# A change to a kernel

A Trainium2 kernel in Tile for eight cores. Each change is traced through the code before it is run; then its result is given, and at the end why.

## The inputs

From the reference program:

~~~python
kernel_name = 'mk_adaln_ffn_d1_seqx_r4_ca6032'
~~~

The reference program's inputs, by name, type and shape, before any split over the cores:

~~~text
x: bfloat16 [8, 512, 256]
cond_256: bfloat16 [8, 64]
L0_cond_q_right: bfloat16 [4, 64]
L0_cond_spectral_gate: bfloat16 [1, 1, 1, 64]
L0_ffn_W_in: bfloat16 [256, 256]
L0_ffn_b_in: bfloat16 [256]
L0_ffn_W_gate: bfloat16 [256, 8]
L0_ffn_b_gate: bfloat16 [8]
L0_ffn_W1: bfloat16 [8, 256, 1024]
L0_ffn_b1: bfloat16 [8, 1024]
L0_ffn_W2: bfloat16 [8, 1024, 256]
L0_ffn_b2: bfloat16 [8, 256]
L0_ffn_W_out: bfloat16 [256, 256]
L0_ffn_b_out: bfloat16 [256]
~~~

## The kernel

This version passes the check below. Lines that stand in the diff are not repeated here, as marked.

~~~python
import concourse.bass as bass
import concourse.tile as tile
from concourse import mybir
BF = mybir.dt.bfloat16
F16 = mybir.dt.float16
F32 = mybir.dt.float32
I32 = mybir.dt.int32
# ... lines 8 to 19 stand in the diff
    return {"x": (("core_a", "core_b", "hbm"), None, None)}
def kernel(tc, ins, outs):
    nc = tc.nc
    out = outs[0]
    ins = {k: v[:] for k, v in ins.items()}
    x = ins["x"]
    V, S, G, PE, SP = nc.vector, nc.scalar, nc.gpsimd, nc.tensor, nc.sync
    with (
        tc.sbuf_pool(name="const", bufs=1) as cp,
        tc.psum_pool(name="acc", bufs=1) as ap,
    ):
        r13 = cp.tile([13, 64], BF, name="r13")
        x_sb = cp.tile([128, 4, 256], BF, name="x_sb")
        win = cp.tile([128, 2, 256], BF, name="win")
        wgate = cp.tile([128, 2, 8], BF, name="wgate")
        rows = cp.tile([1, 520], BF, name="rows")
        binb = cp.tile([128, 256], BF, name="binb")
        b1 = cp.tile([8, 1024], BF, name="b1")
        b2 = cp.tile([8, 256], BF, name="b2")
        wout = cp.tile([128, 2, 256], BF, name="wout")
        SP.dma_start(out=r13[0:8], in_=ins["cond_256"])
        S.dma_start(out=r13[8:12], in_=ins["L0_cond_q_right"])
        SP.dma_start(out=r13[12:13], in_=ins["L0_cond_spectral_gate"].rearrange("a b c d -> (a b c) d"))
        SP.dma_start(out=x_sb[:], in_=x[0].rearrange("(i p) d -> p i d", p=128))
        S.dma_start(out=win[:], in_=ins["L0_ffn_W_in"].rearrange("(k p) c -> p k c", p=128))
        S.dma_start(out=wgate[:], in_=ins["L0_ffn_W_gate"].rearrange("(k p) c -> p k c", p=128))
        S.dma_start(out=rows[:, 0:256], in_=ins["L0_ffn_b_in"].unsqueeze(0))
        S.dma_start(out=rows[:, 256:264], in_=ins["L0_ffn_b_gate"].unsqueeze(0))
        SP.dma_start(out=binb[:], in_=ins["L0_ffn_b_in"].unsqueeze(0).to_broadcast([128, 256]))
        S.dma_start(out=b1[:], in_=ins["L0_ffn_b1"])
        S.dma_start(out=b2[:], in_=ins["L0_ffn_b2"])
        S.dma_start(out=wout[:], in_=ins["L0_ffn_W_out"].rearrange("(k p) c -> p k c", p=128))
        S.dma_start(out=rows[:, 264:520], in_=ins["L0_ffn_b_out"].unsqueeze(0))
        W1 = cp.tile([128, 8 * 2048], BF, name="w1")
        W2 = cp.tile([128, 8 * 2048], BF, name="w2")
        sm = cp.tile([13, 45], BF, name="sm")
        G.memset(sm[:], 0.0)
        for base, row0, table in ((0, 0, LSEL), (16, 8, RSEL)):
            for k, st, step, n, sign in table:
                v = sm[:, base + st : base + st + step * (n - 1) + 1 : step]
                G.affine_select(out=v, in_=v, pattern=[[0, n]], compare_op=ALU.not_equal, fill=float(sign), base=-(row0 + k), channel_multiplier=1)
        G.affine_select(out=sm[:, 32:45], in_=sm[:, 32:45], pattern=[[-1, 13]], compare_op=ALU.not_equal, fill=1.0, base=1, channel_multiplier=1)
        G.affine_select(out=sm[:, 32:33], in_=sm[:, 32:33], pattern=[[0, 1]], compare_op=ALU.not_equal, fill=1.0, base=-12, channel_multiplier=1)
        ident = cp.tile([128, 128], BF, name="ident")
        V.memset(ident[:], 0.0)
# ... lines 65 to 70 stand in the diff
        S.activation(warm[:], half[:, 0:1], ACT.Exp)
        identd = cp.tile([128, 64], BF, name="identd")
# ... lines 73 to 104 stand in the diff
            pq = ps([128, 61], F32, "b0")
            for h in range(2):
                o = pq[64 * h : 64 * h + 64]
                PE.matmul(o[:, 0:8], lhsT=r13[:], rhs=sm[:, 16:32].rearrange("p (k j h) -> p h k j", h=2, j=2)[:, h], start=True, stop=True)
                PE.matmul(o[:, 8:24], lhsT=r13[:], rhs=sm[:, 0:16], start=True, stop=True)
                PE.matmul(o[:, 24:37], lhsT=r13[:], rhs=sm[:, 32:45], start=True, stop=True)
                PE.matmul(o[:, 37:45], lhsT=r13[:], rhs=sm[:, 0:16].rearrange("p (k h j) -> p h k j", h=2, j=4)[:, h], start=True, stop=True)
                PE.matmul(o[:, 45:61], lhsT=r13[:], rhs=sm[:, 16:32], start=True, stop=True)
            cf = cp.tile([128, 61], F32, name="cf")
            V.tensor_copy(cf[:], pq[:])
            sq = cp.tile([128, 12], F32, name="sq")
            ss = cp.tile([128, 2], F32, name="ss")
            V.tensor_mul(sq[:], cf[:, 25:37], cf[:, 25:37])
            prod = cp.tile([128, 2, 2, 4, 4], F32, name="prod")
            V.tensor_mul(
                prod[:, 0],
                cf[:, 8:24].rearrange("p (i k) -> p i k", k=4).unsqueeze(1).to_broadcast([128, 2, 4, 4]),
                cf[:, 0:8].rearrange("p (k j) -> p j k", j=2).unsqueeze(2).to_broadcast([128, 2, 4, 4]),
            )
            V.reduce_sum(ss[:, 0:1], sq[:, 0:8], axis=AX.X)
            V.reduce_sum(ss[:, 1:2], sq[:, 8:12], axis=AX.X)
            V.tensor_mul(
                prod[:, 1],
                cf[:, 37:45].rearrange("p (i k) -> p i k", k=4).unsqueeze(2).to_broadcast([128, 2, 4, 4]),
                cf[:, 45:61].rearrange("p (k j) -> p j k", j=4).unsqueeze(1).to_broadcast([128, 2, 4, 4]),
            )
            V.tensor_scalar_add(ss[:], ss[:], 1e-8)
            rs = cp.tile([128, 2], F32, name="rs")
            G.tensor_tensor(out=rs[:], in0=ss[:], in1=half[:], op=ALU.pow)
            A = cp.tile([128, 16], F32, name="A")
            V.reduce_sum(A[:], prod[:].rearrange("p a b c k -> p (a b c) k"), axis=AX.X)
            scl = cp.tile([128, 1], F32, name="scl")
            V.scalar_tensor_tensor(out=scl[:], in0=rs[:, 0:1], scalar=rs[:, 1:2], in1=cf[:, 24:25], op0=ALU.mult, op1=ALU.mult)
            AA = cp.tile([128, 16], F32, name="AA")
            V.tensor_scalar_mul(AA[:], A[:], scl[:])
            winT = cp.tile([128, 2, 256], BF, name="winT")
            pt = ps([128, 512], BF, "b1")
            for c in range(2):
                for k in range(2):
                    PE.transpose(pt[:, 256 * c + 128 * k : 256 * c + 128 * k + 128], win[:, k, 128 * c : 128 * c + 128], ident[:])
            S.copy(winT[:].rearrange("p a b -> p (a b)"), pt[:])
            xT = cp.tile([128, 2, 512], BF, name="xT")
            for k in range(2):
                pt = ps([128, 512], BF, f"a{k}")
                for i in range(4):
                    PE.transpose(pt[:, 128 * i : 128 * i + 128], x_sb[:, i, 128 * k : 128 * k + 128], ident[:])
                S.copy(xT[:, k, :], pt[:])
            pg = ps([128, 4, 8], F32, "c0")
            for h in range(2):
                for j in range(4):
                    for c in range(2):
                        PE.matmul(pg[64 * h : 64 * h + 64, j, :], lhsT=winT[:, c, 64 * j : 64 * j + 64], rhs=wgate[:, c, :], start=(c == 0), stop=(c == 1))
            wg1 = cp.tile([128, 4, 8], F32, name="wg1")
            S.copy(wg1[:], pg[:])
            pbi = ps([128, 2, 128], F32, "b1")
            for c in range(2):
                PE.matmul(pbi[:, c, :], lhsT=rows[:, 128 * c : 128 * c + 128], rhs=ones[0:1, :], start=True, stop=True)
            binc = cp.tile([128, 2, 128], BF, name="binc")
            S.copy(binc[:], pbi[:])
            plb = ps([128, 8], F32, "c1")
            PE.matmul(plb[:], lhsT=ones[0:1, :], rhs=rows[:, 256:264], start=True, stop=False)
            for c in range(2):
                PE.matmul(plb[:], lhsT=binc[:, c, :], rhs=wgate[:, c, :], start=False, stop=(c == 1))
            lbias = cp.tile([128, 8], F32, name="lbias")
            S.copy(lbias[:], plb[:])
            prw = cp.tile([128, 2, 8, 4], F32, name="prw")
            V.tensor_mul(
                prw[:],
                AA[:, 0:8].rearrange("p (k j) -> p k j", j=4).unsqueeze(2).to_broadcast([128, 2, 8, 4]),
                wg1[:].rearrange("p j e -> p e j").unsqueeze(1).to_broadcast([128, 2, 8, 4]),
            )
            wlf = cp.tile([128, 2, 8], F32, name="wlf")
            V.reduce_sum(wlf[:], prw[:], axis=AX.X)
            wl = cp.tile([128, 2, 2, 8], BF, name="wl")
            V.tensor_copy(wl[:, 0], wlf[:])
            V.tensor_sub(wl[:, 1], wlf[:], wl[:, 0])
            Tb = cp.tile([128, 8, 64], BF, name="Tb")
            for n in range(8):
                if n % 2:
                    S.mul(Tb[:, n, :], identd[:], AA[:, 8 + n : 9 + n])
                else:
                    V.tensor_scalar_mul(Tb[:, n, :], identd[:], AA[:, 8 + n : 9 + n])
            Tbv = Tb[:].rearrange("p (k j) d -> p k (j d)", k=2)
            lg = ps([128, 4, 8], F32, "b0")
            for i in range(4):
                for k in range(2):
                    for q in range(2):
                        PE.matmul(lg[:, i, :], lhsT=xT[:, k, 128 * i : 128 * i + 128], rhs=wl[:, q, k, :], start=(k == 0 and q == 0), stop=(k == 1 and q == 1))
            pw = ps([128, 2, 256], F32, "c0")
            for j in range(2):
                for k in range(2):
                    PE.matmul(pw[:, j, :], lhsT=Tbv[:, k, 128 * j : 128 * j + 128], rhs=win[:, k, :], start=(k == 0), stop=(k == 1))
            weff = cp.tile([128, 2, 256], BF, name="weff")
            S.copy(weff[:], pw[:])
            lgs = cp.tile([128, 4, 8], F32, name="lgs")
            V.tensor_add(lgs[:], lg[:], lbias[:].unsqueeze(1).to_broadcast([128, 4, 8]))
            srt = cp.tile([128, 4, 8], F32, name="srt")
            for i in range(4):
# ... lines 203 to 237 stand in the diff
                for ii in range(2):
                    i = 2 * hf + ii
# ... lines 240 to 298 stand in the diff
            S.activation(ex[:], dl[:], ACT.Exp)
            G.tensor_mul(ex[:], ex[:], mask[:])
            den = cp.tile([128, 4], F32, name="den")
# ... lines 302 to 487 stand in the diff
        every = cp.tile([128, 8, 4, 256], BF, name="every")
        with tc.collective(replica_groups=[list(range(8))], shared_outs=[every[:]], sems=1) as cc:
            (recv,) = cc.sems
            inc = cc.remote_dma_broadcast_einops(
                every[:].rearrange("p r i d -> p r (i d)"), yo[:].rearrange("p i d -> p (i d)"), remote_sem=recv, repeat="R p f -> S p R f"
            )
            cc.wait_inc(recv, inc, acquire=[every[:]])
        for r in range(8):
            SP.dma_start(out=out[r].rearrange("(i p) d -> p i d", p=128), in_=every[:, r])
~~~

## The check

Each version is built for the chip and then run in the instruction-level simulator with its race detector on. The run must end, and the outputs must be finite and agree with the reference within bounds. A version can fail by a data race, a semaphore race, a deadlock, NaN or inf, wrong values, a read of memory that it has not written, or a refusal by the build. The simulator fills memory that was never written with NaN and refuses most reads of bytes that still belong to an earlier tile. Tile gives a tile its slot at its first write; tiles of one tag take their slots in the order in which the code first writes them, while other ready work may be reordered; a deadlock over slots is found when the kernel is built. The race detector takes semaphore waits and drains, with what follows from them, as order. Queue order serves between TensorE's matmuls and transposes, except in the row-tile case below; on another engine it does not order a compute instruction's write after an earlier compute instruction's read, whatever the distance. It also counts as data races, when nothing orders them, two engines on one PSUM bank and 32-partition quadrant, reads included; two matmuls from different row tiles of one tiling mode into one bank and quadrant; and two Pool instructions in which different Q7 cores both read or both write the same 16 partitions, the cores being counted from each operand's start partition. A wait on an engine's compute instruction covers its earlier compute instructions. Most reads of SBUF or PSUM bytes last written under another tensor's name are refused, padding included.

## Change 1, to the kernel above

~~~diff
--- before.py
+++ after.py
@@ -8,12 +8,9 @@
 ALU = mybir.AluOpType
 ACT = mybir.ActivationFunctionType
 AX = mybir.AxisListType
-BLK = 64
-NB = 23
-NBP = NB + 1
-NSLOT = NBP * BLK
-NG = NSLOT // 128
-AT = 3
+NG = 8
+CAP = 512
+NROT = 4
 LSEL = [(0, 0, 5, 4, 1), (1, 4, 10, 2, 1), (1, 1, 10, 2, -1), (2, 7, 1, 2, 1), (2, 2, 11, 2, -1), (3, 9, 3, 2, 1), (3, 3, 3, 2, -1)]
 RSEL = [(0, 0, 5, 4, 1), (1, 1, 13, 2, 1), (1, 4, 7, 2, -1), (2, 2, 5, 2, 1), (2, 8, 5, 2, -1), (3, 3, 6, 2, 1), (3, 6, 6, 2, -1)]
 def input_shard_spec():
@@ -65,6 +62,8 @@
         G.affine_select(out=ident[:], in_=ident[:], pattern=[[-1, 128]], compare_op=ALU.not_equal, fill=1.0, base=0, channel_multiplier=1)
         ones = cp.tile([128, 128], BF, name="ones")
         V.memset(ones[:], 1.0)
+        zeros = cp.tile([1, 512], BF, name="zeros")
+        V.memset(zeros[:], 0.0)
         half = cp.tile([128, 2], F32, name="half")
         V.memset(half[:], -0.5)
         warm = cp.tile([128, 1], F32, name="warm")
@@ -73,32 +72,14 @@
         V.tensor_add(identd[:], ident[:, 0:64], ident[:, 64:128])
         tri = cp.tile([128, 128], BF, name="tri")
         G.affine_select(out=tri[:], in_=ones[:], pattern=[[1, 128]], compare_op=ALU.is_gt, fill=0.0, base=0, channel_multiplier=-1)
-        trii = cp.tile([8, 8], BF, name="trii")
-        G.affine_select(out=trii[:], in_=ones[0:8, 0:8], pattern=[[1, 8]], compare_op=ALU.is_ge, fill=0.0, base=0, channel_multiplier=-1)
-        tri64 = cp.tile([8, 8], BF, name="tri64")
-        V.tensor_scalar_mul(tri64[:], tri[0:8, 0:8], float(BLK))
-        thr = cp.tile([8, 7], F32, name="thr")
-        G.iota(thr[:], pattern=[[BLK, 7]], base=BLK, channel_multiplier=0, allow_small_or_imprecise_dtypes=True)
-        iob = cp.tile([8, NBP], F32, name="iob")
-        G.iota(iob[:], pattern=[[1, NBP]], base=0, channel_multiplier=0, allow_small_or_imprecise_dtypes=True)
-        thb = cp.tile([128, NBP], F32, name="thb")
-        G.iota(thb[:], pattern=[[BLK, NBP]], base=BLK, channel_multiplier=0, allow_small_or_imprecise_dtypes=True)
-        ios0 = cp.tile([128, BLK], F16, name="ios0")
-        G.iota(ios0[:], pattern=[[1, BLK]], base=1, channel_multiplier=0, allow_small_or_imprecise_dtypes=True)
-        rw = cp.tile([128, 4, NBP, 2], BF, name="rw")
-        G.iota(rw[:, :, :, 0], pattern=[[0, 4], [0, NBP]], base=0, channel_multiplier=1, allow_small_or_imprecise_dtypes=True)
-        rt = cp.tile([128, 4, 2], BF, name="rt")
-        G.memset(rt[:], 0.0)
-        for i in range(1, 4):
-            G.memset(rt[:, i, 0:1], 128.0 * i)
+        ra = cp.tile([128, 2, 4, 2], F16, name="ra")
+        for k in range(2):
+            G.iota(ra[:, k, :, 0], pattern=[[128, 4]], base=0, channel_multiplier=1, allow_small_or_imprecise_dtypes=True)
+        ios = cp.tile([128, 1024], F16, name="ios")
+        G.iota(ios[:], pattern=[[1, 1024]], base=1, channel_multiplier=0, allow_small_or_imprecise_dtypes=True)
         iot = cp.tile([128, 512], F16, name="iot")
         G.iota(iot[:], pattern=[[1, 512]], base=0, channel_multiplier=0, allow_small_or_imprecise_dtypes=True)
-        ios = cp.tile([128, NBP, BLK], F16, name="ios")
-        G.iota(ios[:].rearrange("p a b -> p (a b)"), pattern=[[1, NSLOT]], base=1, channel_multiplier=0, allow_small_or_imprecise_dtypes=True)
         po = [ap.tile([128, 2, 256], F32, name=f"po{h}") for h in range(2)]
-        sall = cp.tile([128, NG, 4, 2, BLK], BF, name="sall")
-        s0 = sall[:, 0, :, 0, :]
-        xs = [cp.tile([128, 2, BLK], BF, name=f"xs{q}") for q in range(2)]
         with tc.psum_pool(name="ps", bufs=1) as pp:
             def ps(shape, dt, tag):
                 return pp.tile(shape, dt, name=tag, tag=tag)
@@ -203,35 +184,18 @@
                 V.max(out=srt[:, i, :], in_=lgs[:, i, :])
             mask = cp.tile([128, 4, 8], BF, name="mask")
             V.tensor_tensor(mask[:], lgs[:], srt[:, :, 1:2].to_broadcast([128, 4, 8]), op=ALU.is_ge)
-            sp0 = ps([128, 4], F32, "c1")
-            PE.matmul(sp0[:], lhsT=tri[:], rhs=mask[:, :, 0], start=True, stop=False)
-            for j in range(3):
-                PE.matmul(sp0[:, j + 1 : 4], lhsT=ones[:], rhs=mask[:, j : j + 1, 0].to_broadcast([128, 3 - j]), start=False, stop=False)
-            PE.matmul(sp0[:], lhsT=ones[0:1, :], rhs=ones[0:1, 0:4], start=False, stop=True)
             sl_ps = ps([128, 4, 8], F32, "b1")
             PE.matmul(sl_ps[:], lhsT=tri[:], rhs=mask[:], start=True, stop=False)
             for j in range(3):
                 PE.matmul(sl_ps[:, j + 1 : 4, :], lhsT=ones[:], rhs=mask[:, j : j + 1, :].to_broadcast([128, 3 - j, 8]), start=False, stop=False)
-            pc = ps([8, 1], F32, "b0")
+            PE.matmul(sl_ps[:].rearrange("p i e -> p (i e)"), lhsT=ones[0:1, :], rhs=ones[0:1, 0:32], start=False, stop=True)
+            pc = ps([128, 8], F32, "c1")
             for i in range(4):
-                PE.matmul(pc[:], lhsT=mask[:, i, :], rhs=ones[:, 0:1], start=(i == 0), stop=(i == 3))
-            sl0 = cp.tile([128, 4], F16, name="sl0")
-            V.tensor_mul(sl0[:], sp0[:], mask[:, :, 0])
-            junk = cp.tile([8, 7], F32, name="junk")
-            nbf = cp.tile([8, 1], F32, name="nbf")
-            cnt = cp.tile([8, 1], F32, name="cnt")
-            V.tensor_copy(cnt[:], pc[:])
-            V.tensor_tensor(
-                s0, ios0[:].unsqueeze(1).to_broadcast([128, 4, BLK]), sl0[:].unsqueeze(2).to_broadcast([128, 4, BLK]), op=ALU.is_equal
-            )
-            V.tensor_scalar(out=junk[:], in0=thr[:], scalar1=cnt[:], scalar2=1.0, op0=ALU.is_lt, op1=ALU.add, accum_out=nbf[:])
-            nbb = cp.tile([8, 128], BF, name="nbb")
-            V.tensor_copy(nbb[:], nbf[:].to_broadcast([8, 128]))
-            PE.matmul(sl_ps[:], lhsT=nbb[:], rhs=tri64[:].unsqueeze(1).to_broadcast([8, 4, 8]), start=False, stop=True)
-            pend = ps([1, 8], F32, "c1")
-            PE.matmul(pend[:], lhsT=nbb[:, 0:1], rhs=trii[:], start=True, stop=True)
-            pe_ = ps([8, 1], F32, "b0")
-            PE.matmul(pe_[:], lhsT=trii[:], rhs=nbb[:, 0:1], start=True, stop=True)
+                PE.matmul(pc[:], lhsT=ones[:], rhs=mask[:, i, :], start=(i == 0), stop=(i == 3))
+            icnt = cp.tile([1, 8], I32, name="icnt")
+            V.tensor_scalar_max(icnt[:], pc[0:1, :], 1.0)
+            sl = cp.tile([128, 4, 8], F32, name="sl")
+            V.tensor_mul(sl[:], sl_ps[:], mask[:])
             t_sb = cp.tile([128, 4, 256], BF, name="t_sb")
             for hf in range(2):
                 pt2 = ps([128, 2, 256], F32, f"a{hf}")
@@ -240,59 +204,31 @@
                     for k in range(2):
                         PE.matmul(pt2[:, ii, :], lhsT=xT[:, k, 128 * i : 128 * i + 128], rhs=weff[:, k, :], start=(k == 0), stop=(k == 1))
                     V.tensor_add(t_sb[:, i, :], pt2[:, ii, :], binb[:])
-            px0 = ps([128, 2, BLK], F32, "c0")
-            for h in range(2):
-                for i in range(4):
-                    PE.matmul(px0[:, h, :], lhsT=t_sb[:, i, 128 * h : 128 * h + 128], rhs=s0[:, i, :], start=(i == 0), stop=(i == 3))
-            S.copy(xs[0][:], px0[:])
-            sl = cp.tile([128, 4, 8], F32, name="sl")
-            V.scalar_tensor_tensor(out=sl[:], in0=sl_ps[:], scalar=1.0, in1=mask[:], op0=ALU.add, op1=ALU.mult)
-            base = cp.tile([8, 2], F32, name="base")
-            V.tensor_copy(base[:, 1:2], pe_[:])
-            ends = cp.tile([1, 8], F32, name="ends")
-            V.tensor_copy(ends[:], pend[:])
-            s12 = cp.tile([128, 4, 2], F32, name="s12")
-            ssum = cp.tile([128, 4], F32, name="ssum")
-            V.reduce_max(s12[:, :, 0], sl[:], axis=AX.X)
-            V.reduce_sum(ssum[:], sl[:], axis=AX.X)
-            V.tensor_sub(base[:, 0:1], base[:, 1:2], nbf[:])
-            ecmp = cp.tile([1, NBP, 7], F32, name="ecmp")
-            V.tensor_tensor(
-                ecmp[:], iob[0:1, :].unsqueeze(2).to_broadcast([1, NBP, 7]), ends[:, 0:7].unsqueeze(1).to_broadcast([1, NBP, 7]), op=ALU.is_ge
-            )
-            V.tensor_sub(s12[:, :, 1], ssum[:], s12[:, :, 0])
-            shp = [128, NBP, 4]
-            selc = cp.tile(shp, F32, name="selc")
-            seld = cp.tile(shp, F32, name="seld")
-            sel = cp.tile(shp, F16, name="sel")
-            V.tensor_tensor(selc[:], s12[:, :, 0].unsqueeze(1).to_broadcast(shp), thb[:].unsqueeze(2).to_broadcast(shp), op=ALU.is_le)
-            dsl = cp.tile([128, 4], F32, name="dsl")
-            V.tensor_sub(dsl[:], s12[:, :, 0], s12[:, :, 1])
-            eidx = cp.tile([1, NBP], F32, name="eidx")
-            V.reduce_sum(eidx[:], ecmp[:], axis=AX.X)
-            ge = cp.tile([8, NB], F32, name="ge")
-            oh = cp.tile([8, NB], BF, name="oh")
-            V.tensor_scalar(out=ge[:], in0=iob[:, 0:NB], scalar1=base[:, 0:1], scalar2=None, op0=ALU.is_ge)
-            V.tensor_mul(seld[:], selc[:], dsl[:].unsqueeze(1).to_broadcast(shp))
-            V.scalar_tensor_tensor(out=oh[:], in0=iob[:, 0:NB], scalar=base[:, 1:2], in1=ge[:], op0=ALU.is_lt, op1=ALU.mult)
-            eoff = cp.tile([1, NBP], I32, name="eoff")
-            V.tensor_scalar_mul(eoff[:], eidx[:], 2048.0)
-            V.tensor_add(sel[:], seld[:], s12[:, :, 1].unsqueeze(1).to_broadcast(shp))
-            for b in (1, 2):
-                V.tensor_tensor(
-                    sall[:, b // 2, :, b % 2, :], ios[:, b : b + 1, :].to_broadcast([128, 4, BLK]),
-                    sel[:, b, :].unsqueeze(2).to_broadcast([128, 4, BLK]), op=ALU.is_equal,
-                )
-            pb = ps([128, 10, NB], F32, "c1")
-            for t in range(8):
-                PE.matmul(pb[:, t, :], lhsT=b1[:, 128 * t : 128 * t + 128], rhs=oh[:], start=True, stop=True)
-            for c in range(2):
-                PE.matmul(pb[:, 8 + c, :], lhsT=b2[:, 128 * c : 128 * c + 128], rhs=oh[:], start=True, stop=True)
-            bblk = cp.tile([128, 10, NB], F32, name="bblk")
-            S.copy(bblk[:], pb[:])
             for i in range(4):
                 PE.matmul(po[i // 2][:, i % 2, :], lhsT=ident[:], rhs=x_sb[:, i, :], start=(i % 2 == 0), stop=False)
                 PE.matmul(po[i // 2][:, i % 2, :], lhsT=ones[0:1, :], rhs=rows[:, 264:520], start=False, stop=False)
+            pb = ps([128, 10, 8], F32, "c0")
+            for t in range(10):
+                src = b1[:, 128 * t : 128 * t + 128] if t < 8 else b2[:, 128 * t - 1024 : 128 * t - 896]
+                PE.matmul(pb[:, t, :], lhsT=src, rhs=ident[0:8, 0:8], start=True, stop=True)
+            bcol = cp.tile([128, 10, 8], F32, name="bcol")
+            S.copy(bcol[:], pb[:])
+            cnt = cp.tile([128, 8], F32, name="cnt")
+            incl = cp.tile([128, 8], F32, name="incl")
+            base = cp.tile([128, 8], F32, name="base")
+            ibase = cp.tile([1, 8], I32, name="ibase")
+            V.tensor_copy(cnt[:], pc[:])
+            V.tensor_tensor_scan(out=incl[:], data0=cnt[:], data1=cnt[:], initial=0.0, op0=ALU.add, op1=ALU.bypass)
+            V.tensor_sub(base[:], incl[:], cnt[:])
+            V.tensor_scalar_min(ibase[:], base[0:1, :], 1024.0)
+            slg = cp.tile([128, 4, 8], F32, name="slg")
+            V.tensor_mul(slg[:], mask[:], base[:].unsqueeze(1).to_broadcast([128, 4, 8]))
+            V.tensor_add(slg[:], slg[:], sl[:])
+            s12 = cp.tile([128, 2, 4], F32, name="s12")
+            ssum = cp.tile([128, 4], F32, name="ssum")
+            V.reduce_max(s12[:, 0], slg[:], axis=AX.X)
+            V.reduce_sum(ssum[:], slg[:], axis=AX.X)
+            V.tensor_sub(s12[:, 1], ssum[:], s12[:, 0])
             dl = cp.tile([128, 4, 8], F32, name="dl")
             G.tensor_sub(dl[:], lgs[:], srt[:, :, 0:1].to_broadcast([128, 4, 8]))
             ex = cp.tile([128, 4, 8], F32, name="ex")
@@ -302,186 +238,221 @@
             V.reduce_sum(den[:], ex[:], axis=AX.X)
             V.reciprocal(den[:], den[:])
             w1e = cp.tile([128, 4, 8], F32, name="w1e")
-            V.tensor_tensor(w1e[:], sl[:], s12[:, :, 0:1].to_broadcast([128, 4, 8]), op=ALU.is_equal)
+            V.tensor_tensor(w1e[:], slg[:], s12[:, 0].unsqueeze(2).to_broadcast([128, 4, 8]), op=ALU.is_equal)
             V.tensor_mul(w1e[:], w1e[:], ex[:])
             wm = cp.tile([128, 4], F32, name="wm")
             V.reduce_sum(wm[:], w1e[:], axis=AX.X)
-            w12 = cp.tile([128, 3, 4], F32, name="w12")
-            V.tensor_mul(w12[:, 0], wm[:], den[:])
-            V.tensor_scalar(out=w12[:, 1], in0=w12[:, 0], scalar1=-1.0, scalar2=1.0, op0=ALU.mult, op1=ALU.add)
-            V.tensor_sub(w12[:, 2], w12[:, 0], w12[:, 1])
-            wsel = cp.tile(shp, F32, name="wsel")
-            G.tensor_mul(wsel[:], selc[:], w12[:, 2].unsqueeze(1).to_broadcast(shp))
-            G.tensor_add(rw[:, :, :, 1].rearrange("p i b -> p b i"), wsel[:], w12[:, 1].unsqueeze(1).to_broadcast(shp))
-        mids = [cp.tile([128, 8, BLK], BF, name=f"mid{q}") for q in range(2)]
-        eo = cp.tile([128, 2, NSLOT], BF, name="eo")
+            V.tensor_mul(ra[:, 0, :, 1], wm[:], den[:])
+            V.tensor_scalar(out=ra[:, 1, :, 1], in0=ra[:, 0, :, 1], scalar1=-1.0, scalar2=1.0, op0=ALU.mult, op1=ALU.add)
+        se = [cp.tile([128, 4, CAP], BF, name=f"se{q}") for q in range(3)]
+        sab = cp.tile([128, 2, 4, 1024], BF, name="sab")
+        xs = [cp.tile([128, 2, CAP], BF, name=f"xs{q}") for q in range(2)]
+        mids = [cp.tile([128, 8, CAP], BF, name=f"mid{q}") for q in range(2)]
+        eo = cp.tile([128, 2, 1024 + CAP], BF, name="eo")
         Pm = [cp.tile([128, 512], BF, name=f"P{g}") for g in range(NG)]
         ys = [cp.tile([128, 256], BF, name=f"y{g}") for g in range(NG)]
         tkw = cp.tile([128, NG, 2], F32, name="tkw")
-        names = ["sW%d" % e for e in range(8)] + ["sC", "sS", "sX", "sMa", "sMd", "sA", "pA", "pD", "pX", "pE", "sE", "sT", "sP", "pT", "pY", "sY", "pC"]
+        names = [f"sW{j}" for j in range(16)] + ["sS", "sA", "sD", "sE0", "sE1", "pR", "pE", "sQ", "sP", "pC"]
         sem = {n: tc.alloc_semaphore(n) for n in names}
         with tc.psum_pool(name="ffn", bufs=1) as fp:
-            pma = fp.tile([128, 512], F32, name="pma")
-            pmd_ = fp.tile([128, 512], F32, name="pmd")
-            px = fp.tile([128, 2, 256], F32, name="px")
-            ptk = fp.tile([128, 2, 256], F32, name="ptk")
-            pe2 = fp.tile([128, 2, 256], F32, name="pe2")
-            py = fp.tile([128, 2, 256], F32, name="py")
-            pmd = pmd_[:, 0 : (8 - AT) * BLK].rearrange("p (t s) -> p t s", s=BLK)
+            rot = [fp.tile([128, 512], F32, name=f"rot{q}") for q in range(NROT)]
+            pe2 = [fp.tile([128, 512], F32, name=f"pe{h}") for h in range(2)]
+            prog, uses = [], []
+            def use(kind, a, t, eng):
+                prog.append(("use", len(uses)))
+                uses.append((kind, a, t, eng))
+            for h in range(2):
+                use("X", 0, h, "A")
+            for e in range(8):
+                for t in range(8):
+                    use("M", e, t, "D" if t % 2 else "A")
+                    if t >= 3:
+                        prog.append(("W", e, t - 3))
+                    if t in (4, 5) and e < 7:
+                        use("X", e + 1, t - 4, "A")
+                    if e == 2 and t == 7:
+                        use("T", 0, 0, "D")
+                for t in range(5, 8):
+                    prog.append(("W", e, t))
+            for g in range(NG):
+                use("Y", g, 0, "D" if g % 2 else "A")
+                if g >= 3:
+                    prog.append(("C", g - 3))
+            for g in range(NG - 3, NG):
+                prog.append(("C", g))
+            nth = {"A": 0, "D": 0}
+            order = []
+            for kind, a, t, eng in uses:
+                nth[eng] += 1
+                order.append((eng, nth[eng]))
+            at = {u[:3]: i for i, u in enumerate(uses)}
             done = {
-                (sem["pC"], NG): [W1, W2, eo, *xs, *mids, pma, pmd_, px, ptk, pe2, py, *po, sall, ios, sel, bblk, eoff, t_sb, wout, *ys, *Pm, iot, tkw, rw, rt],
+                (sem["pC"], NG): [W1, W2, eo, *xs, *mids, *rot, *pe2, *po, *se, sab, ios, iot, sl, s12, ra, bcol, icnt, ibase, t_sb, wout, *ys, *Pm, tkw, zeros],
             }
-            final = dict(
-                sC=8, sS=NB - 3, sX=NB - 1, sMa=NB, sMd=NB, sA=NB, pA=NB, pD=NB, pX=NB - 1, pE=NB, sE=NB,
-                sT=NG, sP=NG, pT=NG, pY=NG, sY=NG, **{f"sW{e}": 32 for e in range(8)},
-            )
+            final = dict(sS=8, sA=nth["A"], sD=nth["D"], sE0=8, sE1=8, pR=len(uses), pE=8, sQ=8, sP=NG, **{f"sW{j}": 16 for j in range(16)})
             for n, v in final.items():
                 done[(sem[n], v)] = []
             with tc.tile_critical(name="ffn", done=done):
                 for e in range(8):
-                    sl_ = slice(2048 * e, 2048 * e + 2048)
-                    SP.dma_start(out=W1[:, sl_].rearrange("p (k c) -> p k c", k=2), in_=ins["L0_ffn_W1"][e].rearrange("(k p) c -> p k c", p=128)).then_inc(sem[f"sW{e}"], 16)
-                    SP.dma_start(out=W2[:, sl_].rearrange("p (k c) -> p k c", k=8), in_=ins["L0_ffn_W2"][e].rearrange("(k p) c -> p k c", p=128)).then_inc(sem[f"sW{e}"], 16)
+                    q = slice(2048 * e, 2048 * e + 2048)
+                    SP.dma_start(out=W1[:, q].rearrange("p (k c) -> p k c", k=2), in_=ins["L0_ffn_W1"][e].rearrange("(k p) c -> p k c", p=128)).then_inc(sem[f"sW{2 * e}"], 16)
+                    SP.dma_start(out=W2[:, q].rearrange("p (k c) -> p k c", k=8), in_=ins["L0_ffn_W2"][e].rearrange("(k p) c -> p k c", p=128)).then_inc(sem[f"sW{2 * e + 1}"], 16)
+                def shape(eng, e):
+                    n = eng.value_load(icnt[0:1, e : e + 1], min_val=1, max_val=CAP)
+                    r = eng.shape_register(e)
+                    eng.move_shape([r], [[(1, n)]])
+                    return r
+                def evac(eng, u, r):
+                    kind, a, t, _ = uses[u]
+                    eng.wait_ge(sem["pR"], u + 1)
+                    inc = sem["sA" if eng is S else "sD"]
+                    b = rot[u % NROT]
+                    if kind == "X":
+                        eng.activation(xs[a % 2][:, t, :].shape_from_register(r), b[:].shape_from_register(r), ACT.Copy).then_inc(inc, 1)
+                    elif kind == "M":
+                        o, i_ = mids[a % 2][:, t, :].shape_from_register(r), b[:].shape_from_register(r)
+                        if eng is S:
+                            eng.activation(o, i_, ACT.Relu, bias=bcol[:, t, a : a + 1]).then_inc(inc, 1)
+                        else:
+                            eng.tensor_scalar(out=o, in0=i_, scalar1=bcol[:, t, a : a + 1], scalar2=0.0, op0=ALU.add, op1=ALU.max).then_inc(inc, 1)
+                    elif kind == "T":
+                        eng.tensor_copy(tkw[:], b[:, 0 : 2 * NG].rearrange("p (g c) -> p g c", c=2)).then_inc(inc, 1)
+                    else:
+                        (eng.copy if eng is S else eng.tensor_copy)(ys[a][:], b[:, 0:256]).then_inc(inc, 1)
+                def evac_e(eng, e, h, r):
+                    o = eng.value_load(ibase[0:1, e : e + 1], min_val=0, max_val=1024)
+                    eng.wait_ge(sem["pE"], e + 1)
+                    dst = eo[:, h, bass.ds(o, CAP)]
+                    src = pe2[h][:]
+                    if eng is S:
+                        ii = eng.activation(dst, src, ACT.Identity, bias=bcol[:, 8 + h, e : e + 1])
+                    else:
+                        ii = eng.tensor_scalar(out=dst, in0=src, scalar1=bcol[:, 8 + h, e : e + 1], scalar2=None, op0=ALU.add)
+                    ii.then_inc(sem[f"sE{h}"], 1)
+                def mine(letter, e):
+                    return [u for u, (kind, a, t, eng) in enumerate(uses) if eng == letter and at_expert[u] == e]
+                at_expert, cur = {}, -1
+                for step in prog:
+                    if step[0] == "use":
+                        kind, a, t, eng = uses[step[1]]
+                        if kind == "M":
+                            cur = a
+                        if kind == "Y":
+                            cur = 8
+                        at_expert[step[1]] = cur
+                ra_ = [None] * 9
+                ra_[0] = shape(S, 0)
+                for u in mine("A", -1):
+                    evac(S, u, ra_[0])
                 for e in range(8):
-                    SP.wait_ge(sem[f"sW{e}"], 32)
-                    SP.sem_inc(sem["sC"], 1)
-                for b in range(3, NB):
+                    if e < 7:
+                        ra_[e + 1] = shape(S, e + 1)
+                    for u in mine("A", e):
+                        evac(S, u, ra_[uses[u][1]])
+                    evac_e(S, e, 0, ra_[e])
+                for u in mine("A", 8):
+                    evac(S, u, None)
+                def make_s(e, r):
+                    if e >= 3:
+                        V.wait_ge(sem["pR"], at[("X", e - 3, 1)] + 1)
                     for i in range(4):
-                        ii = G.tensor_scalar(out=sall[:, b // 2, i, b % 2, :], in0=ios[:, b, :], scalar1=sel[:, b, i : i + 1], scalar2=None, op0=ALU.is_equal)
+                        ii = V.tensor_scalar(
+                            out=se[e % 3][:, i, :].shape_from_register(r), in0=ios[:, 0:CAP].shape_from_register(r),
+                            scalar1=sl[:, i, e : e + 1], scalar2=None, op0=ALU.is_equal,
+                        )
                     ii.then_inc(sem["sS"], 1)
-                def evac_e(b):
-                    V.wait_ge(sem["pE"], b + 1)
-                    V.tensor_tensor(
-                        eo[:, :, BLK * b : BLK * b + BLK], pe2[:, :, 0:BLK], bblk[:, 8:10, b : b + 1].to_broadcast([128, 2, BLK]), op=ALU.add
-                    ).then_inc(sem["sE"], 1)
-                def tok_copy(g):
-                    V.wait_ge(sem["pT"], g + 1)
-                    n = 64 if g < NG - 1 else 0
-                    ii = V.tensor_copy(tkw[0:64, g, :], ptk[0:64, 0, 0:2])
-                    if n:
-                        ii = V.tensor_copy(tkw[64:128, g, :], ptk[64:128, 0, 2:4])
-                    ii.then_inc(sem["sT"], 1)
-                def make_P(g):
-                    V.wait_ge(sem["sT"], g + 1)
-                    n = 128 if g < NG - 1 else 64
+                def make_sab(k, i):
+                    V.tensor_scalar(out=sab[:, k, i, :], in0=ios[:], scalar1=s12[:, k, i : i + 1], scalar2=None, op0=ALU.is_equal).then_inc(sem["sQ"], 1)
+                def make_p(g):
+                    V.wait_ge(sem["sD"], order[at[("T", 0, 0)]][1])
                     V.tensor_scalar(
-                        out=Pm[g][0:n], in0=iot[0:n], scalar1=tkw[0:n, g, 0:1], scalar2=tkw[0:n, g, 1:2], op0=ALU.is_equal, op1=ALU.mult
+                        out=Pm[g][:], in0=iot[:], scalar1=tkw[:, g, 0:1], scalar2=tkw[:, g, 1:2], op0=ALU.is_equal, op1=ALU.mult
                     ).then_inc(sem["sP"], 1)
-                for b in range(NB):
-                    m = mids[b % 2]
-                    V.wait_ge(sem["pD"], b + 1)
-                    V.tensor_tensor(
-                        m[:, AT:8, :], pmd, bblk[:, AT:8, b : b + 1].to_broadcast([128, 8 - AT, BLK]), op=ALU.add
-                    ).then_inc(sem["sA"], 1)
-                    if b % 2 == 0 and b:
-                        tok_copy(b // 2 - 1)
-                    V.wait_ge(sem["sA"], b + 1)
-                    V.tensor_scalar_max(m[:, AT:8, :], m[:, AT:8, :], 0.0).then_inc(sem["sMd"], 1)
-                    if b % 2 == 0 and b:
-                        make_P(b // 2 - 1)
-                    if b:
-                        evac_e(b - 1)
-                tok_copy(NG - 1)
-                make_P(NG - 1)
-                evac_e(NB - 1)
-                def evac_y(g):
-                    n = 128 if g < NG - 1 else 64
-                    S.wait_ge(sem["pY"], g + 1)
-                    S.copy(ys[g][0:n], py[0:n, 0]).then_inc(sem["sY"], 1)
-                def relu(b):
-                    S.wait_ge(sem["pA"], b + 1)
-                    for t in range(AT):
-                        ii = S.activation(mids[b % 2][:, t, :], pma[:, BLK * t : BLK * t + BLK], ACT.Relu, bias=bblk[:, t, b : b + 1])
-                    ii.then_inc(sem["sMa"], 1)
-                def evac_x(b):
-                    S.wait_ge(sem["pX"], b)
-                    S.copy(xs[b % 2][:], px[:, :, 0:BLK]).then_inc(sem["sX"], 1)
-                relu(0)
-                evac_x(1)
-                for b in range(NB):
-                    if b + 1 < NB:
-                        relu(b + 1)
-                    if b + 2 < NB:
-                        evac_x(b + 2)
-                    if b >= 3 and b % 2:
-                        evac_y((b - 3) // 2)
-                evac_y(NG - 2)
-                evac_y(NG - 1)
-                def dispatch(b):
-                    for h in range(2):
+                rd = [None] * 9
+                for e in range(2):
+                    rd[e] = shape(V, e)
+                    make_s(e, rd[e])
+                extra = {0: [(make_sab, 0, i) for i in range(4)], 1: [(make_sab, 1, i) for i in range(4)]}
+                for g in range(NG):
+                    extra.setdefault(3 + g // 2, []).append((make_p, g))
+                for e in range(8):
+                    ex_ = list(extra.get(e, []))
+                    for n, u in enumerate(mine("D", e)):
+                        evac(V, u, rd[uses[u][1]])
+                        if ex_:
+                            f, *args = ex_.pop(0)
+                            f(*args)
+                        if n == 1 and e + 2 < 8:
+                            rd[e + 2] = shape(V, e + 2)
+                            make_s(e + 2, rd[e + 2])
+                    for f, *args in ex_:
+                        f(*args)
+                    evac_e(V, e, 1, rd[e])
+                for u in mine("D", 8):
+                    evac(V, u, None)
+                seen = {"A": 0, "D": 0}
+                def need(u):
+                    eng, n = order[u]
+                    if seen[eng] < n:
+                        seen[eng] = n
+                        PE.wait_ge(sem["sA" if eng == "A" else "sD"], n)
+                for h in range(2):
+                    PE.matmul(pe2[h][:], lhsT=zeros[:, 0:128], rhs=zeros[:], start=True, stop=True)
+                rp = [None] * 8
+                rp[0] = shape(PE, 0)
+                for step in prog:
+                    if step[0] == "use":
+                        u = step[1]
+                        kind, a, t, eng = uses[u]
+                        b = rot[u % NROT]
+                        if u >= NROT:
+                            need(u - NROT)
+                        if kind == "X":
+                            if t == 0:
+                                if a:
+                                    rp[a] = shape(PE, a)
+                                PE.wait_ge(sem["sS"], a + 1)
+                            for i in range(4):
+                                mm = PE.matmul(b[:].shape_from_register(rp[a]), lhsT=t_sb[:, i, 128 * t : 128 * t + 128], rhs=se[a % 3][:, i, :].shape_from_register(rp[a]), start=(i == 0), stop=(i == 3))
+                        elif kind == "M":
+                            if t == 0:
+                                PE.wait_ge(sem[f"sW{2 * a}"], 16)
+                                need(at[("X", a, 1)])
+                            for k in range(2):
+                                mm = PE.matmul(b[:].shape_from_register(rp[a]), lhsT=W1[:, 2048 * a + 1024 * k + 128 * t : 2048 * a + 1024 * k + 128 * t + 128], rhs=xs[a % 2][:, k, :].shape_from_register(rp[a]), start=(k == 0), stop=(k == 1))
+                        elif kind == "T":
+                            PE.wait_ge(sem["sQ"], 8)
+                            for g in range(NG):
+                                for i in range(4):
+                                    for k in range(2):
+                                        mm = PE.matmul(b[:, 2 * g : 2 * g + 2], lhsT=sab[:, k, i, 128 * g : 128 * g + 128], rhs=ra[:, k, i, :], start=(i == 0 and k == 0), stop=(i == 3 and k == 1))
+                        else:
+                            if a == 0:
+                                PE.wait_ge(sem["sE0"], 8)
+                                PE.wait_ge(sem["sE1"], 8)
+                            for h in range(2):
+                                mm = PE.matmul(b[:, 0:256], lhsT=eo[:, h, 128 * a : 128 * a + 128], rhs=wout[:, h, :], start=(h == 0), stop=(h == 1))
+                        mm.then_inc(sem["pR"], 1)
+                    elif step[0] == "W":
+                        _, e, t = step
+                        if t == 0:
+                            PE.wait_ge(sem[f"sW{2 * e + 1}"], 16)
+                            if e:
+                                PE.wait_ge(sem["sE0"], e)
+                                PE.wait_ge(sem["sE1"], e)
+                        need(at[("M", e, t)])
+                        for h in range(2):
+                            c = 2048 * e + 256 * t + 128 * h
+                            mm = PE.matmul(pe2[h][:].shape_from_register(rp[e]), lhsT=W2[:, c : c + 128], rhs=mids[e % 2][:, t, :].shape_from_register(rp[e]), start=(t == 0), stop=(t == 7))
+                        if t == 7:
+                            mm.then_inc(sem["pE"], 1)
+                    else:
+                        g = step[1]
+                        PE.wait_ge(sem["sP"], g + 1)
+                        need(at[("Y", g, 0)])
                         for i in range(4):
-                            mm = PE.matmul(px[:, h, 0:BLK], lhsT=t_sb[:, i, 128 * h : 128 * h + 128], rhs=sall[:, b // 2, i, b % 2, :], start=(i == 0), stop=(i == 3))
-                            if h == 0 and i == 0 and b >= 3:
-                                mm._wait_ge(sem["sS"], b - 2)
-                    mm.then_inc(sem["pX"], 1)
-                off = {}
-                def w1(b):
-                    if b:
-                        PE.wait_ge(sem["sMa"], b)
-                    off[b] = r = PE.value_load(eoff[0:1, b : b + 1], min_val=0, max_val=7 * 2048)
-                    PE.wait_ge(sem["sC"], PE.to_reg((r >> 11) + 1))
-                    for t in range(8):
-                        for k in range(2):
-                            mm = PE.matmul(pma[:, BLK * t : BLK * t + BLK] if t < AT else pmd[:, t - AT, :], lhsT=W1[:, bass.ds(r + (1024 * k + 128 * t), 128)], rhs=xs[b % 2][:, k, :], start=(k == 0), stop=(k == 1))
-                            if t == 0 and k == 0 and b:
-                                mm._wait_ge(sem["sX"], b)
-                            if t == AT and k == 0 and b:
-                                mm._wait_ge(sem["sA"], b)
-                        if t == AT - 1:
-                            mm.then_inc(sem["pA"], 1)
-                    mm.then_inc(sem["pD"], 1)
-                def w2(b):
-                    r = off.pop(b)
-                    if b:
-                        PE.wait_ge(sem["sE"], b)
-                    for t in range(8):
-                        for h in range(2):
-                            mm = PE.matmul(pe2[:, h, 0:BLK], lhsT=W2[:, bass.ds(r + (256 * t + 128 * h), 128)], rhs=mids[b % 2][:, t, :], start=(t == 0 and h == 0), stop=(t == 7 and h == 1))
-                            if h == 0 and t in (0, AT):
-                                mm._wait_ge(sem["sMa" if t == 0 else "sMd"], b + 1)
-                    mm.then_inc(sem["pE"], 1)
-                def tokw(g):
-                    if g:
-                        PE.wait_ge(sem["sT"], g)
-                    nb = 2 if g < NG - 1 else 1
-                    for i in range(4):
-                        for part in range(2):
-                            rhs = rt[:, i : i + 1, :].to_broadcast([128, nb, 2]) if part else rw[:, i, 2 * g : 2 * g + nb, :]
-                            mm = PE.matmul(ptk[0 : 64 * nb, 0, 0 : 2 * nb], lhsT=sall[:, g, i, 0:nb, :].rearrange("p b s -> p (b s)"), rhs=rhs, start=(i == 0 and part == 0), stop=(i == 3 and part == 1))
-                    mm.then_inc(sem["pT"], 1)
-                def y(g):
-                    n = 128 if g < NG - 1 else 64
-                    PE.wait_ge(sem["sE"], min(2 * g + 2, NB))
-                    for h in range(2):
-                        mm = PE.matmul(py[0:n, 0, :], lhsT=eo[:, h, 128 * g : 128 * g + n], rhs=wout[:, h, :], start=(h == 0), stop=(h == 1))
-                    mm.then_inc(sem["pY"], 1)
-                def combine(g):
-                    n = 128 if g < NG - 1 else 64
-                    PE.wait_ge(sem["sP"], g + 1)
-                    for i in range(4):
-                        mm = PE.matmul(po[i // 2][:, i % 2, :], lhsT=Pm[g][0:n, 128 * i : 128 * i + 128], rhs=ys[g][0:n, :], start=False, stop=(g == NG - 1 and i % 2 == 1))
-                        if i == 0:
-                            mm._wait_ge(sem["sY"], g + 1)
-                    mm.then_inc(sem["pC"], 1)
-                w1(0)
-                dispatch(1)
-                for b in range(NB):
-                    if b + 1 < NB:
-                        w1(b + 1)
-                    if b + 2 < NB:
-                        dispatch(b + 2)
-                    if b % 2:
-                        tokw(b // 2)
-                    w2(b)
-                    if b >= 3 and b % 2:
-                        y((b - 3) // 2)
-                    if b >= 4 and b % 2 == 0:
-                        combine((b - 4) // 2)
-                tokw(NG - 1)
-                y(NG - 2)
-                combine(NG - 2)
-                y(NG - 1)
-                combine(NG - 1)
+                            mm = PE.matmul(po[i // 2][:, i % 2, :], lhsT=Pm[g][:, 128 * i : 128 * i + 128], rhs=ys[g][:], start=False, stop=(g == NG - 1 and i % 2 == 1))
+                        mm.then_inc(sem["pC"], 1)
         yo = cp.tile([128, 4, 256], BF, name="yo")
         for h in range(2):
             (S.copy if h else V.tensor_copy)(yo[:, 2 * h : 2 * h + 2, :], po[h][:])
~~~

### Trace

1. Hunks in order.
   - Constants: `BLK`, `NB`, `AT` go; `NG = 8`, `CAP = 512`, `NROT = 4` arrive.
   - New `zeros` [1,512].
   - Block iotas go; `ra` F16 and `ios` [128,1024] F16 arrive; `sall` and the early `xs` go.
   - Routing: `sp0`, `pend`, `pe_`, `px0` go; `sl_ps` (tag b1) gains a ones matmul; `pc` moves to tag c1; `icnt` and `sl` are new.
   - Block selection goes; `pb` moves to tag c0; `bcol`, `incl`, `base`, `ibase`, `slg`, `s12` are new.
   - Weights go to `ra`; `se`, `sab`, `xs`, `mids` are resized; 26 semaphores replace 25.
   - Critical section: `rot` (4 banks) and two `pe2` banks, register-shaped operands, a `prog` schedule and new streams on S, V and PE; the Pool stream goes.

2. Space. The first PSUM pool has tags a0, a1, b0, b1, c0, c1 plus `po`: eight banks. The second has 4 + 2 plus `po`: eight. In SBUF the large items are W1 and W2 65,536 bytes, `sab` 16,384, `mids` 16,384, `every` 16,384, `se` 12,288, `Pm` 8,192 and `eo` 6,144. With the remainder the total is near 175 KB against about 208 KiB. Space is closed.

3. Routing arithmetic. `tri` is a strict prefix; the added matmul with `rhs=ones[0:1, 0:32]` adds 1, so `sl` is a 1-based rank times mask. `pc` uses `lhsT=ones[:]`, giving counts on all partitions. The scan gives the inclusive sum, and `base` subtracts the count. `slg` is 1-based over 1 to 1024, which F16 `ios` holds exactly. `ra` holds token 128i + p, at most 511, exact too. Each Vector instruction here has at most one PSUM tensor input, as the Trainium skill's PSUM page requires.

4. Does tag c1 hurt `pc`? It is read by `icnt` and later by `cnt`; no later tile takes c1 in this pool. `pb` takes c0 after `pw`, whose reader is `S.copy(weff[:], pw[:])`; Tile waits for it. `pb` column t is b1[e, 128t+p] for t < 8; t=8 gives the b2 slice 0:128 and t=9 gives 128:256. These indices hold.

5. Schedule counts. Uses: 2 + 64 + 14 + 1 + 8 = 89 `pR` increments. A: 16 X + 32 M + 4 Y = 52. D: 32 M + 1 T + 4 Y = 37. S within expert 0 serves M0, M2, M4, X(1,0), X(1,1), M6, which is the order of `uses`. V serves M1, M3, M5, M7, and in expert 2 also T, its 13th. So `order` numbers match each engine's own increments; only one engine increments each semaphore, and each `sW` has one DMA of 16. No wait has two sources.

6. Deadlock in the first trips? V runs `make_s(0)` and `make_s(1)` first, giving sS=2. PE waits for sS≥1, writes rot0 and rot1, and S evacuates. M(0,0) is use 2 and needs X(0,1), `sA≥2`. M(0,2) is use 4, on rot0, and needs use 0. W(0,0) follows M(0,3). X(1,0) needs sS≥2, already coming. V's `make_s(2)` follows M(0,3) with no PSUM wait. No cycle appears here.

7. Middle trip, expert 2. V pops `make_sab` four times in each of experts 0 and 1, so sQ=8 precedes T. T is emitted after M(2,7) and W(2,4); V serves M7, T, then `evac_e(2)`, whose pE≥3 follows W(2,7). PE's W(2,5..7) need M5, M6, M7 only. `make_s(4)` waits for X(1,1), already used in expert 0. `make_p(0)` in expert 3 waits for sD≥13, earlier on V itself.

8. Last trip. `make_p` ends in expert 6, giving sP=8. After W(7,7), S and V run `evac_e(7)`; PE waits for sE0≥8 and sE1≥8, then Y0. Y4 reuses the rot of Y0 through `need(u - NROT)`. `C` needs sP and the Y count, and pC reaches 8. Every value in `final` is reached: sE0=8, sE1=8, pE=8, sS=8.

9. Buffer reuse. `xs[(e+1)%2]` is rewritten after `pR` of X(e+1,t), which follows the M(e-1) matmuls on TensorE, whose matmuls complete in program order by the Trainium skill's TensorE page. `mids[e%2][t]` is rewritten after `pR` of M(e,t), later than W(e-2,t). `se[e%3]` has its explicit `pR` wait. PE writes `pe2` for expert e after sE0≥e and sE1≥e. Successive overlapping `eo` writes on S are separated through sE0, PE and pE; likewise on V through sE1. The Y reads follow both. Each bank passes between engines by a semaphore.

10. Are unwritten columns read? `evac_e` reads all 512 columns of `pe2` while W writes only n. The two `zeros` matmuls with start=True fill both banks first, and `zeros` is memset and listed in `done`. A later start clears bits, not data, per the Trainium skill's PSUM page, so the tails are old finite values. `xs`, `mids`, `se` and rot are written and read with the same n. Closed.

11. Does tail garbage reach the output? Expert e writes `eo` at base[e] for 512 columns; expert e+1 starts at base[e]+cnt[e] and overwrites the tail. Total slots are 512·2 = 1024. Expert 7 has cnt ≤ 512, so columns to 1024 are covered. Zero counts give n=1 but an equal next base, so the junk is overwritten; the highest end is 1024+512 = 1536, the width of `eo`. Values are right.

12. T: sixteen columns in one bank, one group at a time, each start clearing only finished groups. `po` takes `start=(i % 2 == 0)` for half 0; half 1 finds cleared bits and overwrites. Later combine matmuls use start=False on those banks alone. Weights: `ra[:,0]` belongs to the larger slot, `ra[:,1]` is one minus it, and `sab` index k matches.

13. Operand legality. T mixes `sab` bf16 with `ra` F16; the Trainium skill does not say that 2-byte types must match. Register shapes use ids 0 to 7, one per expert on S, V and PE, bounded 1 to 512, so none is rewritten while in use. The builder's treatment of `shape_from_register` is not visible; no printed rule refuses it.

14. Weighing: no fault was found on any schedule. The riskiest access is the full-width `pe2` read beside an n-wide write, closed by the two `zeros` matmuls and by the later `eo` overwrites. Remaining doubt lies with the register shapes and the mixed 2-byte operands. The forecast is that the version passes.

Verdict before the run: it passes the check (chance of passing: 72 in 100).

### Result

The version passed the check.

## Why change 1 passed

A near version deadlocked:

~~~text
concourse.bass_interp.DeadlockException: Deadlock detected!
 Core 2 deadlocked waiting for Sem97 (barrier_Pool_Activation_PE_DVE_SP_release), sem=0 is_ge 1 in instruction I-2148
 Core 2 deadlocked waiting for Sem97 (barrier_Pool_Activation_PE_DVE_SP_release), sem=0 is_ge 1 in instruction I-2146
~~~

From that version to this one:

~~~diff
--- before.py
+++ after.py
@@ -253,5 +253,5 @@
         ys = [cp.tile([128, 256], BF, name=f"y{g}") for g in range(NG)]
         tkw = cp.tile([128, NG, 2], F32, name="tkw")
-        names = [f"sW{j}" for j in range(16)] + ["sS", "sA", "sD", "sE0", "sE1", "pR", "pE", "sQ", "sT", "sP", "pC"]
+        names = [f"sW{j}" for j in range(16)] + ["sS", "sA", "sD", "sE0", "sE1", "pR", "pE", "sQ", "sP", "pC"]
         sem = {n: tc.alloc_semaphore(n) for n in names}
         with tc.psum_pool(name="ffn", bufs=1) as fp:
@@ -290,5 +290,5 @@
                 (sem["pC"], NG): [W1, W2, eo, *xs, *mids, *rot, *pe2, *po, *se, sab, ios, iot, sl, s12, ra, bcol, icnt, ibase, t_sb, wout, *ys, *Pm, tkw, zeros],
             }
-            final = dict(sS=8, sA=nth["A"], sD=nth["D"], sE0=8, sE1=8, pR=len(uses), pE=8, sQ=8, sT=1, sP=NG, **{f"sW{j}": 16 for j in range(16)})
+            final = dict(sS=8, sA=nth["A"], sD=nth["D"], sE0=8, sE1=8, pR=len(uses), pE=8, sQ=8, sP=NG, **{f"sW{j}": 16 for j in range(16)})
             for n, v in final.items():
                 done[(sem[n], v)] = []
~~~

The place most easily broken is the list of end values that `tc.tile_critical(name="ffn", done=done)` publishes: each pair in `done`, those added from `final` included, must be reached by a real increment. In this version each one is: `sS`, `sE0`, `sE1`, `pE`, `sQ` and `sP` reach 8, `sA` 52, `sD` 37, `pR` 89, each of the sixteen `sW` 16, and `pC` 8. The T hand-over has no semaphore of its own. `evac` counts it on `sD` as the 13th increment, and `make_p` waits with `V.wait_ge(sem["sD"], order[at[("T", 0, 0)]][1])`.

The near version also listed `sT` in `names` and `sT=1` in `final`. The two versions differ in those two lines only, and no line here increments `sT`, so its count stayed 0. A wait for the declared value 1 can then never end.

The message shows I-2148 and I-2146 on Core 2 held at `barrier_Pool_Activation_PE_DVE_SP_release`, sem=0. It does not name `sT`. Every count that a Tile kernel announces is waited for at its end, so the wait for `sT` at 1 never ends and the barrier's release never comes; which engine stands at that wait the message does not say. The rule follows: a value declared in `done` must be attained.

Register-shaped operands and the mixed bf16 and F16 matmul also passed.

The trace in hindsight. The forecast was right. Step 8 decided it with "Every value in `final` is reached", resting on step 5's counts of 89, 52 and 37, which recount correctly; that is the check the near version fails. Step 1 is false in "`icnt` and `sl` are new" and in listing "`base`" and "`s12`" as new: the removed lines already made `sl` [128, 4, 8], `base` [8, 2] and `s12` [128, 4, 2]; here `sl` moves and the other two change shape to [128, 8] and [128, 2, 4]. Step 1 is also false in saying that `se` and `sab` "are resized": no removed line made a tile of either name, so both are new, while `ios`, listed as arriving, existed before as [128, 24, 64]. Step 13 left the builder's treatment of `shape_from_register` and the mix of `sab` with `ra` open; the pass settles both for the build and simulator, while a chip was not run.

To carry over. When a change rewrites a critical section's semaphores, match every entry of the declared end values against the instructions that increment it, and recount the totals. A declared semaphore that nothing increments can hang the run.
